# Gated attention, retention and top-3 mixture-of-experts decoder layer over eight batches

A Trainium2 kernel in raw Bass, and a series of changes to it. Each change is traced through the code, then its result is given.

Eight batches of 256 tokens pass through attention in eight steps, one per pair of heads, while the previous batch's projection, retention and routing run inside the same steps. PE accumulates in PSUM banks such as `xb`, `zb`, `ob` and `tb`; ACT takes exponentials and copies, DVE does normalisation, residuals and routing, and Pool builds the retention products and scatters token rows to `xs` by expert. SP then loads each tile's expert weights and token rows, PE runs the two expert products, and Pool scatters the results to `ys`. Semaphores with one running count per batch or per pair order all of it, and `dispatched` adds 16 for each scatter to `xs`. Pool and DVE also wait on counters that they raise themselves, such as `p_chain` and `v_chain`, before they reuse their own results.

## The inputs

The reference program's inputs, by name, type and shape:

~~~text
x: float32 [8, 256, 128]
ctx_1024: float32 [8, 256, 128]
L0_attn_norm_w: float32 [128]
L0_attn_Wq: float32 [128, 1024]
L0_attn_Wkv: float32 [128, 2048]
L0_attn_Wout: float32 [1024, 128]
L0_attn_Wg: float32 [128, 16]
L0_ffn_Wg: float32 [128, 12]
L0_ffn_Wup: float32 [12, 128, 512]
L0_ffn_bup: float32 [12, 512]
L0_ffn_Wdown: float32 [12, 512, 128]
L0_ffn_bdown: float32 [12, 128]
~~~

## The kernel

This version passes the check below. Parts that the changes do not touch are left out, as marked.

~~~python
from contextlib import ExitStack
import numpy as np
import concourse.bass as bass
from concourse import mybir
F32 = mybir.dt.float32
F32R = mybir.dt.float32r
BF16 = mybir.dt.bfloat16
I32 = mybir.dt.int32
ALU = mybir.AluOpType
ACT = mybir.ActivationFunctionType
AX = mybir.AxisListType
P = 128
B, S, D = 8, 256, 128
T = S // P
NT = B * T
H, DH = 16, 64
PAIRS = H // 2
BLOCKS = 3
RH, RD = 16, 8
HALF = RH * RD * RD // 2
E, HID, TOPK = 12, 512, 3
HC = HID // P
N = B * S
SLOTS = 256
HALVES = SLOTS // P
TILES = (N * TOPK + E * (SLOTS - 1)) // SLOTS
EARLY = -(-((B - 2) * S * TOPK - E * (SLOTS - 1)) // SLOTS)
LATE = TILES - EARLY
DEPTH = 6
AHEAD = 4
CAP = N + SLOTS
PAD = S + SLOTS
ROWS = E * CAP + SLOTS
ROW = D + 1
SKIP = 1 << 20
FOUT = 4
SCALE = DH ** -0.5
NEG = -3.0e38
FOUND = 3.0e38
LN_EPS = 1e-5
RMS_EPS = float(np.finfo(np.float32).eps)
MAGIC = float(0x5F3759DF)
MAX8 = 8
LGW = E + MAX8
def retention_tables():
# ... lines 46 to 53 left out
    sign = np.tile([-1.0, 1.0], half)
    out = []
    for s, g in ((scale, decay), (1.0 / scale, 1.0 / decay)):
        for f, w in ((np.cos(angle), np.ones(RD)), (np.sin(angle), sign)):
            t = np.repeat(f.astype(np.float64) * s, 2, axis=1) * w
            out.append((g[:, :, None] * t[:, None, :]).reshape(S, RH * RD))
    return np.stack(out).reshape(4, T, P, D).transpose(2, 0, 1, 3).astype(np.float32).copy()
def bc(ap, dim, n):
    shape = list(ap.shape)
    return ap.unsqueeze(dim).broadcast_to(shape[:dim] + [n] + shape[dim:])
def decoder(nc, x, ctx, norm_w, wq, wkv, wout, wg, f_wg, f_wup, f_bup, f_wdown, f_bdown, tables, out):
    with ExitStack() as stack:
        def sb(name, shape, dt=F32):
            return stack.enter_context(nc.sbuf_tensor(name, shape, dt))
        def bank(name):
            return stack.enter_context(nc.psum_tensor(name, [P, 512], F32))
        def sem(name):
            return stack.enter_context(nc.semaphore(name))
# ... lines 72 to 80 left out
        bup_rows = sb("bup_rows", [E * HC, P])
        w3_all = sb("w3_all", [P, NT, TOPK])
        wqk_hi = sb("wqk_hi", [P, 2, H * DH], F32R)
        wqk_lo = sb("wqk_lo", [P, 2, H * DH], F32R)
# ... lines 85 to 154 left out
        last3 = sb("last3", [P, T, MAX8])
        same = sb("same", [P, T, TOPK, E])
        samew = sb("samew", [P, T, TOPK, E])
        slot_i = sb("slot_i", [P, T, TOPK], I32)
        result_row = sb("result_row", [P, T, TOPK], I32)
        packed = sb("packed", [P, T, TOPK, ROW])
        padding = sb("padding", [P, PAD // P, ROW])
        count = sb("count", [P, E])
# ... lines 163 to 171 left out
        eid = sb("eid", [P, LATE])
        rows = sb("rows", [P, LATE])
        whole = sb("whole", [P, E])
        begun = sb("begun", [P, E])
        ahead = sb("ahead", [P, E])
        used = sb("used", [P, E])
        base = sb("base", [P, E + 1])
        jump = sb("jump", [P, E])
        tau256 = sb("tau256", [P, LATE])
        first_plan = sb("first_plan", [P, 2, EARLY], I32)
        plan = sb("plan", [P, 2, LATE], I32)
        pad_row = sb("pad_row", [P, E], I32)
        wup_sb = sb("wup_sb", [P, DEPTH, HID])
        wdn_sb = sb("wdn_sb", [P, DEPTH, HC, D])
        row_i = sb("row_i", [P, DEPTH, HALVES], I32)
        bup_now = sb("bup_now", [P, DEPTH, HC])
        bdn_now = sb("bdn_now", [P, DEPTH, D])
        xg = sb("xg", [P, DEPTH, HALVES, ROW])
        wup_hi = sb("wup_hi", [P, 2, HID], F32R)
        wup_lo = sb("wup_lo", [P, 2, HID], F32R)
        xgT_hi = sb("xgT_hi", [P, 2, SLOTS], F32R)
        xgT_lo = sb("xgT_lo", [P, 2, SLOTS], F32R)
        hT = sb("hT", [P, 2, HC, SLOTS])
        y_sb = sb("y_sb", [P, DEPTH, HALVES, D])
        y_in = sb("y_in", [P, TOPK * FOUT * D])
        y3 = [a[:, 0:TOPK * FOUT * D].rearrange("p (k n d) -> p k n d", k=TOPK, n=FOUT) for a in (
            wkv_sb, y_in,
            p_sb[:, :, :, :].rearrange("p a h k -> p (a h k)"), pT[:, :, :, :].rearrange("p a h k -> p (a h k)"))]
        spare = sb("spare", [P, 1])
        spare_p = sb("spare_p", [P, 4])
        sc = stack.enter_context(nc.psum_tensor("sc", [P, 3, 512], F32))
        zb = bank("zb")
        tb = [bank("tb_a"), bank("tb_b")]
        ob = bank("ob")
        xb = bank("xb")
        ffn_up = [[sc[:, 0, :], sc[:, 2, :]], tb]
        ffn_T = sc[:, 1, :]
        def state_bank(b, half):
            return ob if b == B - 1 and half else xb
        def ffn_out(n):
            return ob if n > 1 and n % 2 == 0 else zb
        FIRST, OTHERS = slice(0, P), slice(P, H * DH)
        LAST_CHAIN = 3
        def score_bank(w, h):
            return 1 if h else 2 * w
        def score_place(w, h):
            return score_bank(w, h) - w
        ld_x, ld_xs, ld_wq, ld_wk, ld_wv, ld_wo, ld_n, ld_g, ld_tab, ld_ctx, stored = (
            sem(n) for n in ("ld_x", "ld_xs", "ld_wq", "ld_wk", "ld_wv", "ld_wo", "ld_n", "ld_g", "ld_tab", "ld_ctx", "stored"))
        ld_e = [sem(f"ld_e{u}") for u in range(DEPTH)]
        ld_b = [sem(f"ld_b{u}") for u in range(DEPTH)]
        scattered = [sem(f"scattered{u}") for u in range(DEPTH)]
        dispatched, padded, ld_y = sem("dispatched"), sem("padded"), [sem(f"ld_y{c}") for c in range(NT // FOUT)]
        consts = sem("consts")
        consts_v = sem("consts_v")
        tables_ready = sem("tables_ready")
        pe_bup, a_bup, a_wqk = sem("pe_bup"), sem("a_bup"), sem("a_wqk")
        stat1 = sem("stat1")
        pe_S, pe_T, pe_PV, pe_Z, pe_XT, pe_G, pe_V, pe_OUT, pe_RET, pe_XN, pe_LG = (
            sem(n) for n in ("pe_S", "pe_T", "pe_PV", "pe_Z", "pe_XT", "pe_G", "pe_V", "pe_OUT",
                             "pe_RET", "pe_XN", "pe_LG"))
        v_nm, v_split, v_xlo, v_rg, v_norm, v_V, v_x1, v_x2, v_xn2, v_ret, v_xc3, v_xn3, v_lg, v_dl, v_xrn, v_chain = (
            sem(n) for n in ("v_nm", "v_split", "v_xlo", "v_rg", "v_norm", "v_V", "v_x1", "v_x2", "v_xn2", "v_ret", "v_xc3", "v_xn3",
                             "v_lg", "v_dl", "v_xrn", "v_chain"))
        a_P, a_PA, a_qk, a_hi_wv, a_PT, a_V, a_xT, a_xN, a_ge, a_xn3T, a_el = (
            sem(n) for n in ("a_P", "a_PA", "a_qk", "a_hi_wv", "a_PT", "a_V", "a_xT", "a_xN", "a_ge", "a_xn3T", "a_el"))
        p_kv, p_q, p_sum, p_ret, p_pack, p_keep, p_cell, p_chain = (
            sem(n) for n in ("p_kv", "p_q", "p_sum", "p_ret", "p_pack", "p_keep", "p_cell", "p_chain"))
# ... lines 240 to 242 left out
        xs = nc.dram_tensor("tokens_by_expert", (ROWS, ROW), F32, kind="Internal").ap()
        ys = nc.dram_tensor("results_by_token", (TOPK * N, D), F32, kind="Internal").ap()
        def at(b, per, k):
            if isinstance(b, tuple):
                return b[0] * per + (b[1] * per + k)
            return b * per + k
        def wait(eng, s, value):
            if not isinstance(value, int) or value > 0:
                eng.wait_ge(s, value)
        def back(b):
            return (b[0], b[1] - 1) if isinstance(b, tuple) else b - 1
        def after(b):
            return (b[0], b[1] + 1) if isinstance(b, tuple) else b + 1
        def tile_of(b, t):
            return (b[0] * T + (b[1] * T + t)) if isinstance(b, tuple) else b * T + t
        def lagged(cur, prev, s, lag):
            b = cur if s >= lag else prev
            if b is None:
                return None
            return b, (s - lag) % PAIRS
        block = stack.enter_context(nc.Block())
        @block.sync
        def _(sp):
# ... lines 266 to 276 left out
            with sp.Fori(0, B - 1) as i:
                sp.wait_ge(p_kv, i + 1)
                sp.dma_start(ctx_b[:, :, :], ctx_v[bass.ds(i + 1, 1)].rearrange("a p t d -> p (a t) d")).then_inc(ld_ctx, 16)
            dn_v = f_wdown.rearrange("e (c p) d -> e p c d", p=P)
            def load(n, table, k):
# ... lines 282 to 285 left out
                e = sp.value_load(table[0:1, 1, k:k + 1], min_val=0, max_val=E - 1)
                sp.dma_start(wup_sb[:, u, :], f_wup[bass.ds(e, 1)].rearrange("a p n -> p (a n)")).then_inc(ld_e[u], 16)
                sp.dma_start(wdn_sb[:, u, :, :], dn_v[bass.ds(e, 1)].rearrange("a p c d -> p (a c) d")).then_inc(ld_e[u], 16)
                if n == 0:
                    sp.wait_ge(dispatched, (1 + (B - 2) * T * TOPK) * 16)
                if n == EARLY:
                    sp.wait_ge(dispatched, (1 + B * T * TOPK) * 16)
                sp.dma_start(xg[:, u, :, :], xs[bass.ds(r, SLOTS), :].rearrange("(a p) w -> p a w", p=P)).then_inc(ld_e[u], 16)
            sp.wait_ge(v_first, 1)
            for n in range(DEPTH):
                load(n, first_plan, n)
            sp.wait_ge(v_pad, 1)
            with sp.Fori(0, E) as i:
                r = sp.value_load(pad_row[0:1, bass.ds(i, 1)], min_val=0, max_val=E * CAP - PAD)
                sp.dma_start(xs[bass.ds(r, PAD), :].rearrange("(a p) w -> p a w", p=P), padding[:, :, :]).then_inc(padded, 16)
            for n in range(DEPTH, EARLY):
                load(n, first_plan, n)
# ... lines 303 to 305 left out
            for u in range(DEPTH):
                sp.wait_ge(scattered[u], len(range(u, TILES, DEPTH)) * HALVES * 16)
            y_v = ys.rearrange("(k n p) d -> p k n d", k=TOPK, p=P)
            for c in range(NT // FOUT):
                for k in range(TOPK):
                    n = slice(c * FOUT, (c + 1) * FOUT)
                    sp.dma_start(y3[c][:, k, :, :], y_v[:, k, n, :]).then_inc(ld_y[c], 16)
# ... lines 313 to 319 left out
        def _(pool):
# ... lines 321 to 341 left out
            pool.iota(tau[:, :], [[1, LATE]], base=0, channel_multiplier=0, **exact).then_inc(tables_ready, 1)
            pool.iota(result_row[:, :, :], [[P, T], [N, TOPK]], base=0, channel_multiplier=1).then_inc(tables_ready, 1)
            pool.memset(padding[:, :, 0:D], 0.0).then_inc(tables_ready, 1)
            pool.iota(padding[:, :, D:ROW].bitcast(I32), [[0, PAD // P], [0, 1]], base=SKIP, channel_multiplier=0).then_inc(tables_ready, 1)
            pool.affine_select(out=upto[:, :, :], in_=upto[:, :, :], compare_op=ALU.is_ge, fill=0.0, base=0,
                               pattern=[[1, E], [-1, E]], channel_multiplier=0).then_inc(tables_ready, 1)
            pool.wait_ge(tables_ready, 7)
            pool.dma_start(xs[E * CAP:ROWS, :].rearrange("(a p) w -> p a w", p=P), padding[:, 0:SLOTS // P, :]).then_inc(dispatched, 16)
            pool.memset(spare_p[:, :], 0.0).then_inc(p_cell, 1)
            pool.wait_ge(ld_tab, 16)
            pool.wait_ge(v_split, 5)
            LINKS = 3 + 1 + 3
            BASE = 6
            def rotate(b, link0, src, dst, which):
                c, s = tab[:, 2 * which], tab[:, 2 * which + 1]
                def pairs(a):
                    return a.rearrange("p t (n two) -> p t n two", two=2)
                pool.tensor_tensor(kq1[:, :, :], src[:, :, :], c, ALU.mult).then_inc(p_chain, 1)
                for a, o in ((0, 1), (1, 0)):
                    pool.tensor_tensor(pairs(kq2[:, :, :])[:, :, :, a], pairs(src[:, :, :])[:, :, :, o],
                                       pairs(s)[:, :, :, a], ALU.mult).then_inc(p_chain, 1)
                pool.wait_ge(p_chain, at(b, LINKS, BASE + link0 + 3))
                return pool.tensor_tensor(dst[:, :, :], kq1[:, :, :], kq2[:, :, :], ALU.add)
            def outer(b):
                pool.wait_ge(ld_ctx, at(b, 16, 16))
                wait(pool, pe_RET, at(b, 4, 0))
                rotate(b, 0, ctx_b, kt, 1).then_inc(p_chain, 1)
                pool.wait_ge(p_chain, at(b, LINKS, BASE + 4))
                for t in range(T):
                    k = kt[:, t, :].rearrange("p (h d) -> p h d", h=RH)
                    v = ctx_b[:, t, :].rearrange("p (h e) -> p h e", h=RH)
                    o = kv[:, t, :, :].rearrange("p a (h d e) -> p (a h) d e", d=RD, e=RD)
                    ins = pool.tensor_tensor(o, bc(k, 3, RD), bc(v, 2, RD), ALU.mult)
                ins.then_inc(p_kv, 1)
            def retained(b):
                for t in range(T):
                    for half in range(2):
                        pool.wait_ge(v_ret, at(b, 4, 2 * t + half + 1))
                        n = 2 * (2 * t + half)
                        q4, q2 = sum4[:, :, :], sum2[:, :, :]
                        pr = prod[:, half, :].rearrange("p (n d) -> p n d", d=RD)
                        pool.tensor_tensor(q4, pr[:, :, 0:4], pr[:, :, 4:8], ALU.add).then_inc(p_sum, 1)
                        pool.wait_ge(p_sum, at(b, 8, n + 1))
                        pool.tensor_tensor(q2, q4[:, :, 0:2], q4[:, :, 2:4], ALU.add).then_inc(p_sum, 1)
                        pool.wait_ge(p_sum, at(b, 8, n + 2))
                        pool.tensor_tensor(ret[:, t, half * 64:(half + 1) * 64], q2[:, :, 0], q2[:, :, 1], ALU.add).then_inc(p_ret, 1)
            def queries(b):
                pool.wait_ge(v_xn2, at(b, 1, 1))
                rotate(b, 4, xn2, qt, 0).then_inc(p_q, 1)
            def carry(n):
                return pool.tensor_tensor(spare_p[:, n:n + 1], tri[:, 0:1], tri[:, 0:1], ALU.mult)
            def pack(b):
                pool.wait_ge(v_xn3, at(b, 1, 1))
                wait(pool, dispatched, at(b, 16 * T * TOPK, 16))
                carry(0)
                for t in range(T):
                    ins = pool.tensor_copy(packed[:, t, :, 0:D], bc(xn3[:, t, :], 1, TOPK))
                ins.then_inc(p_pack, 1)
            def dispatch(b):
                if b == B - 1:
                    pool.wait_ge(padded, E * 16)
                pool.wait_ge(v_slot, at(b, 1, 1))
                pool.wait_ge(p_pack, at(b, 1, 1))
                carry(1)
                for t in range(T):
                    for k in range(TOPK):
                        pool.indirect_dma_start(
                            out=xs, out_offset=bass.IndirectOffsetOnAxis(ap=slot_i[:, t, k:k + 1], axis=0),
                            in_=packed[:, t, k, :], in_offset=None).then_inc(dispatched, 16)
            def keep(b):
                pool.wait_ge(v_x2, at(b, 1, 1))
                carry(2)
                pool.tensor_copy(x_all[:, bass.ds(tile_of(b, 0), T), :], x2b[:, :, :]).then_inc(p_keep, 1)
            outer(0)
            with pool.Fori(0, B - 2) as i:
                queries((i, 0))
                retained((i, 0))
                keep((i, 0))
                pack((i, 0))
                outer((i, 1))
                dispatch((i, 0))
            queries(B - 2)
            retained(B - 2)
            keep(B - 2)
            outer(B - 1)
            pack(B - 2)
            dispatch(B - 2)
            queries(B - 1)
            retained(B - 1)
            keep(B - 1)
            pack(B - 1)
            dispatch(B - 1)
            for n in range(TILES):
                u = n % DEPTH
                pool.wait_ge(p_cell, n + 1)
                pool.wait_ge(f_y, n + 1)
                carry(3).then_inc(p_cell, 1)
                for a in range(HALVES):
                    pool.indirect_dma_start(
                        out=ys, out_offset=bass.IndirectOffsetOnAxis(ap=row_i[:, u, a:a + 1], axis=0),
                        in_=y_sb[:, u, a, :], in_offset=None,
                        bounds_check=TOPK * N - 1, oob_is_err=False).then_inc(scattered[u], 16)
        @block.scalar
        def _(act):
            act.dma_start(wq_sb[:, :], wq).then_inc(ld_wq, 16)
            act.dma_start(normw_sb[:, :], norm_w.rearrange("(p a) -> p a", a=1)).then_inc(ld_n, 16)
            act.dma_start(wg_sb[:, :], wg).then_inc(ld_g, 16)
            def high_q(c):
                act.activation(wqk_hi[:, 0, c], wq_sb[:, c], ACT.Copy, scale=SCALE).then_inc(a_wqk, 1)
            def high_k(c):
                act.activation(wqk_hi[:, 1, c], wkv_sb[:, c], ACT.Copy).then_inc(a_wqk, 1)
            def xT_out(b):
                act.wait_ge(pe_XT, at(b, 1, 1))
                act.activation(xN[:, :], zb[:, S:2 * S], ACT.Copy, scale=normw_sb[:, 0:1])
                act.activation(xN_hi[:, :], zb[:, S:2 * S], ACT.Copy, scale=normw_sb[:, 0:1]).then_inc(a_xN, 1)
            def next_x(b):
                act.wait_ge(v_xlo, at(b, 1, 1))
                if b != 0:
                    act.wait_ge(pe_Z, at(back(b), PAIRS, PAIRS))
                act.activation(xT_hi[:, :], xN_hi[:, :], ACT.Copy)
                act.activation(xT_lo[:, :], xN_lo[:, :], ACT.Copy).then_inc(a_xT, 1)
            def qk_out(b, s):
                act.wait_ge(pe_Z, at(b, PAIRS, s + 1))
                act.activation(qk[:, :, :].rearrange("p h j -> p (h j)"), zb[:, :], ACT.Copy).then_inc(a_qk, 1)
            def probs(b, s):
                act.wait_ge(v_nm, at(b, PAIRS, s + 1))
                w = s % 2
                for h in (1, 0):
# ... lines 470 to 472 left out
                    act.activation(p_sb[:, w, h, P:3 * P], sc[:, k, 0:S], ACT.Exp, bias=nmx[:, w, 1, n:n + 1],
                                   accum_out=total[:, w, 1, h:h + 1]).then_inc(a_PA if h else a_P, 1)
            def pT_out(b, s):
                act.wait_ge(pe_T, at(b, PAIRS, s + 1))
                wait(act, v_norm, at(b, PAIRS, s - 1))
                for h in range(2):
                    ins = act.activation(pT[:, s % 2, h, :], tb[h][:, :], ACT.Copy)
                ins.then_inc(a_PT, 1)
            def v_out(b, n, src, t, half):
                act.wait_ge(pe_V, at(b, 4, n))
                act.activation(v_sb[:, t, half * 8:half * 8 + 8, 0:DH], src[:, :].rearrange("p (h d) -> p h d", h=8), ACT.Copy).then_inc(a_V, 1)
# ... lines 484 to 542 left out
            def biases(n):
# ... lines 544 to 549 left out
                e = act.value_load(table[0:1, 1, k:k + 1], min_val=0, max_val=E - 1)
                act.dma_start(bup_now[:, u, :], bup_sb[:, bass.ds(e, 1), :].rearrange("p a c -> p (a c)")).then_inc(ld_b[u], 16)
                act.dma_start(bdn_now[:, u, :], f_bdown[bass.ds(e, 1), :].broadcast_to([P, D])).then_inc(ld_b[u], 16)
            def up_high(n):
                u = n % DEPTH
                act.wait_ge(ld_e[u], (n // DEPTH + 1) * 48)
                act.activation(wup_hi[:, n % 2, :], wup_sb[:, u, :], ACT.Copy).then_inc(f_w, 1)
            def tile(n):
                if n + 1 < TILES:
                    up_high(n + 1)
                gelu(n)
                if n + AHEAD < TILES:
                    biases(n + AHEAD)
# ... lines 563 to 576 left out
        def _(pe):
            pe.wait_ge(consts, 1)
            def x_T(b):
                pe.wait_ge(v_xrn, at(b, 1, 1))
                for t in range(T):
                    ins = pe.transpose(zb[:, S + t * P:S + (t + 1) * P], xrn[:, t, :], ident[:, :])
                ins.then_inc(pe_XT, 1)
            def split_product(o, lhs, rhs, last):
                for n, (l, m) in enumerate(((0, 0), (0, 1), (1, 0))):
                    ins = pe.matmul(o, lhs[l], rhs[m], start=(n == 0), stop=(last and n == 2), skip_group_check=True)
                return ins
# ... lines 588 to 604 left out
            def scores(b, s):
                w = s % 2
                wait(pe, a_P, at(b, PAIRS, s - 1))
                if b == 0 and s == 0:
                    pe.wait_ge(consts, 5)
# ... lines 610 to 622 left out
            def turn(b, s):
                pe.wait_ge(a_P, at(b, PAIRS, s + 1))
                wait(pe, a_PT, at(b, PAIRS, s))
                if s == 1:
                    pe.wait_ge(v_V, at(b, 2, 2))
                    pe.wait_ge(a_V, at(b, 2, 2))
                for h in range(2):
                    for k in range(BLOCKS):
                        pe.transpose(tb[h][:, k * P:(k + 1) * P], p_sb[:, s % 2, h, k * P:(k + 1) * P], ident[:, :])
                pe.wait_ge(v_rg, at(b, PAIRS, s + 1))
                for t in range(T):
                    ins = pe.transpose(tb[t][:, BLOCKS * P:], rg[:, s % 2, t, :], ident[:, :])
                ins.then_inc(pe_T, 1)
            def weigh(b, s):
                pe.wait_ge(a_PT, at(b, PAIRS, s + 1))
                wait(pe, v_norm, at(b, PAIRS, s))
                if s == 0:
                    pe.wait_ge(v_V, at(b, 2, 2))
                    pe.wait_ge(a_V, at(b, 2, 2))
                for t in range(T):
                    for h in range(2):
                        ins = pe.matmul(ob[h * DH:(h + 1) * DH, t * P:S], v_sb[:, t, 2 * s + h, :],
                                        pT[:, s % 2, h, t * S:(2 + t) * P], start=(t == 0), stop=(t == 1), skip_group_check=True)
                ins.then_inc(pe_PV, 1)
            def expert_biases():
                pe.wait_ge(ld_wo, 48)
                pe.wait_ge(a_V, 1)
                pe.transpose(xb[:, 0:E * HC], bup_rows[:, :], ident[0:E * HC, 0:E * HC]).then_inc(pe_bup, 1)
            def gates(b, older):
                if older is not None:
                    pe.wait_ge(v_lg, at(older, 1, 1))
                else:
                    pe.wait_ge(ld_g, 16)
                for t in range(T):
                    ins = pe.matmul(xb[:, 32 + t * H:32 + (t + 1) * H], xN[:, t * P:(t + 1) * P], wg_sb[:, :], start=True, stop=True)
                ins.then_inc(pe_G, 1)
            def values(b, prev):
                pe.wait_ge(a_ge, at(b, 1, 1))
                if prev is not None:
                    pe.wait_ge(v_filled, at(prev, 1, 1))
                if b == 0:
                    pe.wait_ge(v_split, 5)
                plan = ((xb, 0, 0), (zb, 1, 1), (tb[0], 0, 1), (tb[1], 1, 0))
                for n, (dst, t, half) in enumerate(plan):
                    if n == 1:
                        pe.wait_ge(a_qk, at(b, PAIRS, 3))
                    if n == 2:
                        pe.wait_ge(a_PT, at(b, PAIRS, 1))
                    c, k = slice(t * P, (t + 1) * P), slice(half * 512, half * 512 + 512)
                    split_product(dst[:, :], (xT_hi[:, c], xT_lo[:, c]), (wv_hi[:, k], wv_lo[:, k]), True).then_inc(pe_V, 1)
            def project(cur, b):
                pe.wait_ge(a_bup, 1)
                if cur is not None:
                    pe.wait_ge(a_V, at(cur, 2, 1))
                else:
                    pe.wait_ge(v_filled, at(b, 1, 1))
                pe.wait_ge(v_norm, at(b, PAIRS, PAIRS))
                for t in range(T):
                    for s in range(PAIRS):
                        ins = pe.matmul(xb[:, t * P:(t + 1) * P], oT[:, s, t, :], wout_sb[:, s, :],
                                        start=(t == 0 and s == 0), stop=(s == PAIRS - 1), skip_group_check=True)
                return ins
            def state(b, t, half):
                n = 2 * t + half
                o = state_bank(b, half)
                if n == 0:
                    pe.wait_ge(v_x1, at(b, 1, 1))
                    pe.wait_ge(p_kv, at(b, 1, 1))
                elif b != B - 1:
                    pe.wait_ge(v_ret, at(b, 4, n))
                elif n > 1:
                    pe.wait_ge(v_ret, at(b, 4, n - 1))
                if t:
                    pe.matmul(o[:, :], ones[:, :], kv[:, 0, half, :], start=True, stop=False)
                pe.matmul(o[:, :], tri[:, :], kv[:, t, half, :], start=(t == 0), stop=True).then_inc(pe_RET, 1)
            def ffn_in(b):
                pe.wait_ge(v_xc3, at(b, 1, 1))
                pe.wait_ge(v_ret, at(b, 4, 4))
                for t in range(T):
                    ins = pe.transpose(xb[:, t * P:(t + 1) * P], xc3[:, t, :], ident[:, :])
                ins.then_inc(pe_XN, 1)
            def logits(b):
                pe.wait_ge(a_xn3T, at(b, 1, 1))
                for t in range(T):
                    ins = pe.matmul(xb[:, t * E:(t + 1) * E], xn3T[:, t * P:(t + 1) * P], fwg_sb[:, :], start=True, stop=True)
                ins.then_inc(pe_LG, 1)
            def counts(cur, b):
                pe.wait_ge(v_hit, at(b, 1, 1))
                if cur is not None:
                    pe.wait_ge(a_ge, at(cur, 1, 1))
                o = [xb[:, 64 + n * E:64 + (n + 1) * E] for n in range(3)]
                pe.matmul(o[0], tri16[:, :], hit16[:, 0, :], start=True, stop=True)
                pe.matmul(o[1], ones16[:, :], hit16[:, 0, :], start=True, stop=False)
                pe.matmul(o[1], tri16[:, :], hit16[:, 1, :], start=False, stop=True)
                pe.matmul(o[2], ones16[:, :], hit16[:, 0, :], start=True, stop=False)
                pe.matmul(o[2], ones16[:, :], hit16[:, 1, :], start=False, stop=True).then_inc(pe_CNT, 1)
            def step(cur, prev, nxt, older, s):
                if cur is not None:
                    scores(cur, s)
                if prev is not None:
                    if s in (4, 5):
                        state(prev, s - 4, 0)
                if cur is not None and s + 1 < PAIRS:
                    qk_of(cur, s + 1, nxt)
                elif cur is not None and nxt is not None:
                    qk_of(nxt, 0, None)
                if cur is not None and s == 0:
                    gates(cur, older)
                if prev is not None and s == 7:
                    ffn_in(prev)
                if (w := lagged(cur, prev, s, 1)) and (cur is not None or s < 1):
                    turn(*w)
                if prev is not None and s == 2:
                    project(cur, prev).then_inc(pe_OUT, 1)
                if prev is not None and s == 7:
                    logits(prev)
                if (w := lagged(cur, prev, s, 2)) and (cur is not None or s < 2):
                    weigh(*w)
                if s == 3 and nxt is not None:
                    pe.wait_ge(a_qk, at(cur, PAIRS, s + 2))
                    x_T(nxt)
                if cur is not None:
                    if s == 1:
                        values(cur, prev)
                if prev is None and s == 3:
                    expert_biases()
                if prev is not None:
                    if s in (4, 5):
                        state(prev, s - 4, 1)
                if older is not None:
                    counts(cur, older)
            def batch(cur, prev, nxt):
                for s in range(1, PAIRS):
                    step(cur, prev, nxt, None, s)
                step(nxt, cur, None, prev, 0)
            x_T(0)
            qk_of(0, 0, None)
            step(0, None, 1, None, 0)
# ... lines 761 to 765 left out
            def turn_tokens(n):
                u = n % DEPTH
                pe.wait_ge(ld_e[u], (n // DEPTH + 1) * 48)
                wait(pe, f_xg, n)
                for a in range(HALVES):
                    ins = pe.transpose(ffn_T[:, a * P:(a + 1) * P], xg[:, u, a, 0:D], ident[:, :])
                ins.then_inc(f_T, 1)
            def up(n):
                pe.wait_ge(f_xg, n + 1)
                wait(pe, f_gelu, 2 * (n - 1))
                for k in range(HC):
                    c = slice(k * P, (k + 1) * P)
                    ins = split_product(ffn_up[n % 2][k // 2][:, (k % 2) * SLOTS:(k % 2 + 1) * SLOTS],
                                        (wup_hi[:, n % 2, c], wup_lo[:, n % 2, c]),
                                        (xgT_hi[:, n % 2, :], xgT_lo[:, n % 2, :]), True)
                    if k % 2:
                        ins.then_inc(f_up, 1)
            def down(n):
                u = n % DEPTH
                pe.wait_ge(f_gelu, 2 * (n + 1))
                wait(pe, f_y, n if n == 1 else n - 1)
                if n == 2:
                    pe.wait_ge(v_ret, B * 4)
                for a in range(HALVES):
                    for k in range(HC):
                        ins = pe.matmul(ffn_out(n)[:, a * D:(a + 1) * D], hT[:, n % 2, k, a * P:(a + 1) * P],
                                        wdn_sb[:, u, k, :], start=(k == 0), stop=(k == HC - 1))
                ins.then_inc(f_dn, 1)
            b = B - 1
            turn(b, PAIRS - 1)
            weigh(b, PAIRS - 2)
            counts(None, b - 1)
            weigh(b, PAIRS - 1)
            turn_tokens(0)
            project(None, b).then_inc(pe_OUT, 1)
            up(0)
            turn_tokens(1)
            state(b, 0, 0)
            state(b, 0, 1)
            down(0)
            up(1)
            turn_tokens(2)
            state(b, 1, 0)
            state(b, 1, 1)
            down(1)
            up(2)
            turn_tokens(3)
            ffn_in(b)
            logits(b)
            down(2)
            counts(None, b)
            for n in range(LAST_CHAIN, TILES):
                if n + 1 < TILES:
                    turn_tokens(n + 1)
                up(n)
                if n > LAST_CHAIN:
                    down(n - 1)
            down(TILES - 1)
        @block.vector
        def _(dve):
            dve.memset(ones[:, :], 1.0).then_inc(consts_v, 1)
            dve.memset(base[:, E:E + 1], float(E * CAP))
            dve.memset(lg[:, :, E:LGW], NEG).then_inc(consts_v, 1)
            dve.memset(pick[:, :, TOPK:MAX8], NEG).then_inc(consts_v, 1)
            dve.memset(ones16[:, :], 1.0).then_inc(consts_v, 1)
            dve.wait_ge(tables_ready, 8)
# ... lines 832 to 841 left out
            def link1(ins):
                n1[0] += 1
                ins.then_inc(stat1, 1)
                dve.wait_ge(stat1, n1[0])
            def first_stats(a, z):
                for n in range(a, z):
                    ins = dve.bn_stats(st6[:, n, :], x_all[:, n, :])
                return ins
            def first_moments(a, z):
                for n in range(a, z):
                    ins = dve.bn_aggr(mv[:, n, :], st6[:, n, :])
                return ins
            def first_scale(a, z):
                link1(dve.tensor_scalar(ms[:, a:z], mv[:, a:z, 1], 1.0 + RMS_EPS, LN_EPS * RMS_EPS, ALU.mult, ALU.add))
                rsqrt(link1, rs1[:, a:z], ms[:, a:z], z - a)
# ... lines 857 to 860 left out
            CHAIN = 50
            sent = [0]
            def chain(i=None):
                def link(ins, carry=False):
                    sent[0] += 1
                    ins.then_inc(v_chain, 1)
                    dve.wait_ge(v_chain, sent[0] if i is None else i * CHAIN + sent[0])
                    if carry:
                        dve.memset(spare[:, :], 0.0)
                return link
            def norm_in(b):
                wait(dve, pe_XT, at(b, 1, 0))
                for t in range(T):
                    n = tile_of(b, t)
                    ins = dve.tensor_scalar(xrn[:, t, :], x_all[:, bass.ds(n, 1), :].rearrange("p a d -> p (a d)"),
                                            mv[:, bass.ds(n, 1), 0], rs1[:, bass.ds(n, 1)], ALU.subtract, ALU.mult)
                ins.then_inc(v_xrn, 1)
            def maxima(b, s):
                dve.wait_ge(pe_S, at(b, PAIRS, s + 1))
                w = s % 2
                dve.tensor_reduce(nmx[:, w, 0, :], sc[:, w:w + 2, S:S + P], AX.X, ALU.max, negate=True)
                dve.tensor_reduce(nmx[:, w, 1, :], sc[:, w:w + 2, 0:S], AX.X, ALU.max, negate=True).then_inc(v_nm, 1)
            def x_low(b):
                dve.wait_ge(a_xN, at(b, 1, 1))
                dve.tensor_tensor(xN_lo[:, :], xN[:, :], xN_hi[:, :], ALU.subtract).then_inc(v_xlo, 1)
            def ratio(b, s, link):
                if s == 0:
                    dve.wait_ge(a_ge, at(b, 1, 1))
                    link(dve.tensor_scalar(gate1[:, :, :], gexp[:, :, :], 1.0, None, ALU.add))
                    link(dve.reciprocal(gate[:, :, :], gate1[:, :, :]))
                dve.wait_ge(a_P, at(b, PAIRS, s + 1))
                link(dve.reciprocal(rr[:, :, :], total[:, s % 2, :, :]))
                dve.tensor_tensor(rg[:, s % 2, :, :].rearrange("p t (h d) -> p t h d", h=2), bc(rr[:, :, :], 3, DH),
                                  bc(gate[:, :, 2 * s:2 * s + 2], 3, DH), ALU.mult).then_inc(v_rg, 1)
            def scale_out(b, s):
                dve.wait_ge(pe_PV, at(b, PAIRS, s + 1))
                dve.tensor_tensor(oT[:, s, :, :], ob[:, 0:S].rearrange("p (t i) -> p t i", t=T),
                                  pT[:, s % 2, :, BLOCKS * P:], ALU.mult).then_inc(v_norm, 1)
            def v_out(b, n, src, t, half):
                dve.wait_ge(pe_V, at(b, 4, n))
                dve.tensor_copy(v_sb[:, t, half * 8:half * 8 + 8, 0:DH], src[:, :].rearrange("p (h d) -> p h d", h=8)).then_inc(v_V, 1)
            def centre(link, src, dst):
                for t in range(T):
                    ins = dve.bn_stats(bst[:, t, :], src[:, t, :])
                link(ins, carry=True)
                for t in range(T):
                    ins = dve.bn_aggr(bmv[:, t, :], bst[:, t, :])
# ... lines 908 to 911 left out
            def deviation(link, dst):
                link(dve.tensor_scalar(dst[:, :], bmv[:, :, 1], LN_EPS, None, ALU.add))
                rsqrt(link, dst[:, :], dst[:, :], T)
            def first_residual(b, link):
                dve.wait_ge(pe_OUT, at(b, 1, 1))
                ins = dve.tensor_tensor(x1b[:, :, :], x_all[:, bass.ds(tile_of(b, 0), T), :],
                                        xb[:, 0:S].rearrange("p (t d) -> p t d", t=T), ALU.add)
                ins.then_inc(v_x1, 1)
                dve.wait_ge(v_x1, at(b, 1, 1))
                centre(link, x1b, xn2).then_inc(v_xn2, 1)
# ... lines 922 to 932 left out
            def second_residual(b, link):
                dve.wait_ge(p_ret, at(b, 4, 4))
                for t in range(T):
                    ins = dve.scalar_tensor_tensor(x2b[:, t, :], ret[:, t, :], brs[:, t:t + 1], x1b[:, t, :], ALU.mult, ALU.add)
                ins.then_inc(v_x2, 1)
                dve.wait_ge(v_x2, at(b, 1, 1))
                centre(link, x2b, xc3).then_inc(v_xc3, 1)
            def scale_third():
                for t in range(T):
                    ins = dve.tensor_scalar(xn3[:, t, :], xc3[:, t, :], brs3[:, t:t + 1], None, ALU.mult)
                ins.then_inc(v_xn3, 1)
# ... lines 944 to 953 left out
            def choose(link):
                link(dve.tensor_copy(pick[:, :, 0:TOPK], top[:, :, 0:TOPK]), carry=True)
                for t in range(T):
                    ins = dve.match_replace(rep[:, t, :], pick[:, t, :], lg[:, t, :], FOUND)
                link(ins)
                dve.tensor_single_scalar(hit16[:, :, :], rep[:, :, 0:E], FOUND, ALU.is_equal).then_inc(v_hit, 1)
                link(dve.tensor_single_scalar(hit[:, :, :], rep[:, :, 0:E], FOUND, ALU.is_equal))
# ... lines 961 to 971 left out
            def route_c(b, link):
                dve.wait_ge(v_filled, at(b, 1, 2))
                dve.memset(spare[:, :], 0.0)
                for t in range(T):
                    ins = dve.max(last3[:, t, :], slot1[:, t, :])
                wait(dve, dispatched, at(b, 16 * T * TOPK, 16))
                link(ins)
                dve.tensor_scalar(slot_i[:, :, :], last3[:, :, 0:TOPK], -1.0, None, ALU.add)
                link(dve.tensor_tensor(same[:, :, :, :], bc(slot1[:, :, :], 2, TOPK), bc(last3[:, :, 0:TOPK], 3, E), ALU.is_equal))
                dve.tensor_copy(packed[:, :, :, D].bitcast(I32), result_row[:, :, :]).then_inc(v_slot, 1)
                link(dve.tensor_tensor(samew[:, :, :, :], same[:, :, :, :], bc(cwb[:, :, :], 2, TOPK), ALU.mult))
                dve.tensor_scalar(result_row[:, :, :], result_row[:, :, :], float(S), None, ALU.add)
                link(dve.tensor_reduce(w3_all[:, bass.ds(tile_of(b, 0), T), :], samew[:, :, :, :], AX.X, ALU.add))
            def step(cur, prev, nxt, older, s, link):
                if (w := lagged(cur, prev, s, 1)) and (cur is not None or s < 1):
# ... lines 987 to 1019 left out
            def batch(cur, prev, nxt, link):
                for s in range(2, PAIRS):
                    step(cur, prev, nxt, None, s, link)
                    if s == 2 and nxt is not None:
                        norm_in(nxt)
                for s in range(2):
                    step(nxt, cur, None, prev, s, link)
            def low_q(c):
                dve.scalar_tensor_tensor(wqk_lo[:, 0, c], wq_sb[:, c], SCALE, wqk_hi[:, 0, c], ALU.mult, ALU.subtract).then_inc(v_split, 1)
            def low_k(c):
                dve.tensor_tensor(wqk_lo[:, 1, c], wkv_sb[:, c], wqk_hi[:, 1, c], ALU.subtract).then_inc(v_split, 1)
# ... lines 1031 to 1056 left out
            M = N // SLOTS
            def tile_ends(link, todo):
                link(dve.tensor_tensor(uptot[:, :, :], upto[:, :, :], bc(todo, 1, E), ALU.mult))
                link(dve.tensor_reduce(ends[:, :], uptot[:, :, :], AX.X, ALU.add))
            def tile_rows(link, total, n, table):
# ... lines 1062 to 1066 left out
                dve.tensor_reduce(eid[:, 0:n], past[:, 0:n, :], AX.X, ALU.add)
                link(dve.tensor_reduce(rows[:, 0:n], moved[:, 0:n, :], AX.X, ALU.add))
                dve.tensor_scalar(table[:, 1, :], eid[:, 0:n], float(E - 1), None, ALU.min)
                link(dve.tensor_tensor(rows[:, 0:n], rows[:, 0:n], tau256[:, 0:n], ALU.add))
# ... lines 1071 to 1102 left out
            def results(n):
                u = n % DEPTH
                dve.wait_ge(f_dn, n + 1)
                dve.tensor_tensor(y_sb[:, u, :, :], ffn_out(n)[:, 0:HALVES * D].rearrange("p (a d) -> p a d", a=HALVES),
                                  bc(bdn_now[:, u, :], 1, HALVES), ALU.add).then_inc(f_y, 1)
# ... lines 1108 to 1145 left out
            def linkp(ins):
                fin[0] += 1
                ins.then_inc(v_fin, 1)
                dve.wait_ge(v_fin, fin[0])
            dve.wait_ge(p_keep, B)
            for c in range(NT // FOUT):
                dve.wait_ge(ld_y[c], 16 * TOPK)
                for k in range(TOPK):
                    for n in range(c * FOUT, (c + 1) * FOUT):
# ... lines 1155 to 1159 left out
_INS = ['x', 'ctx_1024', 'L0_attn_norm_w', 'L0_attn_Wq', 'L0_attn_Wkv', 'L0_attn_Wout', 'L0_attn_Wg', 'L0_ffn_Wg',
        'L0_ffn_Wup', 'L0_ffn_bup', 'L0_ffn_Wdown', 'L0_ffn_bdown']
def kernel(**inputs):
# ... lines 1163 to 1169 left out
    for name, a in arrays.items():
        args.append(nc.dram_tensor(name, a.shape, mybir.dt.from_np(a.dtype), kind="ExternalInput").ap())
    args.append(nc.dram_tensor("out_0", (B, S, D), F32, kind="ExternalOutput").ap())
# ... lines 1173 to 1176 left out
~~~

## The check

Each version is built for the chip and then run in the instruction-level simulator with its race detector on. The run must end, and the outputs must be finite and agree with the reference within bounds. A version can fail by a data race (a PSUM bank conflict among them), a semaphore race, a deadlock, NaN or inf, wrong values, a read of memory that it has not written, or a refusal by the build. The simulator fills memory that was never written with NaN and refuses most reads of bytes that still belong to an earlier tile.

## Change 1, to the kernel above

This one passes the check and is taken as given; a later change starts from it.

~~~diff
--- before.py
+++ after.py
@@ -198,7 +198,7 @@
             wkv_sb, y_in,
             p_sb[:, :, :, :].rearrange("p a h k -> p (a h k)"), pT[:, :, :, :].rearrange("p a h k -> p (a h k)"))]
         spare = sb("spare", [P, 1])
-        spare_p = sb("spare_p", [P, 4])
+        spare_p = sb("spare_p", [P, 3 + T * TOPK])
         sc = stack.enter_context(nc.psum_tensor("sc", [P, 3, 512], F32))
         zb = bank("zb")
         tb = [bank("tb_a"), bank("tb_b")]
@@ -397,17 +397,20 @@
                 for t in range(T):
                     ins = pool.tensor_copy(packed[:, t, :, 0:D], bc(xn3[:, t, :], 1, TOPK))
                 ins.then_inc(p_pack, 1)
-            def dispatch(b):
+            def dispatch(b, pace=None):
                 if b == B - 1:
                     pool.wait_ge(padded, E * 16)
                 pool.wait_ge(v_slot, at(b, 1, 1))
                 pool.wait_ge(p_pack, at(b, 1, 1))
                 carry(1)
-                for t in range(T):
-                    for k in range(TOPK):
-                        pool.indirect_dma_start(
-                            out=xs, out_offset=bass.IndirectOffsetOnAxis(ap=slot_i[:, t, k:k + 1], axis=0),
-                            in_=packed[:, t, k, :], in_offset=None).then_inc(dispatched, 16)
+                for n in range(T * TOPK):
+                    if pace is not None and n:
+                        pace(n)
+                        carry(3 + n)
+                    t, k = divmod(n, TOPK)
+                    pool.indirect_dma_start(
+                        out=xs, out_offset=bass.IndirectOffsetOnAxis(ap=slot_i[:, t, k:k + 1], axis=0),
+                        in_=packed[:, t, k, :], in_offset=None).then_inc(dispatched, 16)
             def keep(b):
                 pool.wait_ge(v_x2, at(b, 1, 1))
                 carry(2)
@@ -670,15 +673,15 @@
                         pe.wait_ge(a_PT, at(b, PAIRS, 1))
                     c, k = slice(t * P, (t + 1) * P), slice(half * 512, half * 512 + 512)
                     split_product(dst[:, :], (xT_hi[:, c], xT_lo[:, c]), (wv_hi[:, k], wv_lo[:, k]), True).then_inc(pe_V, 1)
-            def project(cur, b):
+            def project(cur, b, pairs):
                 pe.wait_ge(a_bup, 1)
                 if cur is not None:
                     pe.wait_ge(a_V, at(cur, 2, 1))
                 else:
                     pe.wait_ge(v_filled, at(b, 1, 1))
                 pe.wait_ge(v_norm, at(b, PAIRS, PAIRS))
-                for t in range(T):
-                    for s in range(PAIRS):
+                for s in pairs:
+                    for t in range(T):
                         ins = pe.matmul(xb[:, t * P:(t + 1) * P], oT[:, s, t, :], wout_sb[:, s, :],
                                         start=(t == 0 and s == 0), stop=(s == PAIRS - 1), skip_group_check=True)
                 return ins
@@ -733,7 +736,9 @@
                 if (w := lagged(cur, prev, s, 1)) and (cur is not None or s < 1):
                     turn(*w)
                 if prev is not None and s == 2:
-                    project(cur, prev).then_inc(pe_OUT, 1)
+                    project(cur, prev, range(0, PAIRS // 2))
+                if prev is not None and s == 3:
+                    project(cur, prev, range(PAIRS // 2, PAIRS)).then_inc(pe_OUT, 1)
                 if prev is not None and s == 7:
                     logits(prev)
                 if (w := lagged(cur, prev, s, 2)) and (cur is not None or s < 2):
@@ -797,7 +802,7 @@
             counts(None, b - 1)
             weigh(b, PAIRS - 1)
             turn_tokens(0)
-            project(None, b).then_inc(pe_OUT, 1)
+            project(None, b, range(PAIRS)).then_inc(pe_OUT, 1)
             up(0)
             turn_tokens(1)
             state(b, 0, 0)
~~~

## Change 2, on top of change 1

This one passes the check and is taken as given; later changes start from it.

~~~diff
--- before.py
+++ after.py
@@ -422,7 +422,15 @@
                 keep((i, 0))
                 pack((i, 0))
                 outer((i, 1))
-                dispatch((i, 0))
+                def pace(n):
+                    cur = (i, 2)
+                    if n in (1, 4):
+                        pool.wait_ge(v_nm, at(cur, PAIRS, 3 + n // 4))
+                    if n in (2, 5):
+                        pool.wait_ge(a_P, at(cur, PAIRS, 3 + n // 4))
+                    if n == 3:
+                        pool.wait_ge(v_norm, at(cur, PAIRS, 1))
+                dispatch((i, 0), pace)
             queries(B - 2)
             retained(B - 2)
             keep(B - 2)
~~~

## Change 3, on top of change 2

~~~diff
--- before.py
+++ after.py
@@ -404,9 +404,8 @@
                 pool.wait_ge(p_pack, at(b, 1, 1))
                 carry(1)
                 for n in range(T * TOPK):
-                    if pace is not None and n:
+                    if pace is not None:
                         pace(n)
-                        carry(3 + n)
                     t, k = divmod(n, TOPK)
                     pool.indirect_dma_start(
                         out=xs, out_offset=bass.IndirectOffsetOnAxis(ap=slot_i[:, t, k:k + 1], axis=0),
~~~

The carry between a pace wait and its scatter is removed, and pace is also called for n equal to 0. Two things are to be checked: whether an indirect_dma_start may directly follow a pace wait with no Pool instruction between them, and whether carry(1) alone orders all six scatters after the writes of slot_i and packed.

`pace` consists of waits alone: `v_nm` for n of 1 and 4, `a_P` for 2 and 5, `v_norm` for 3. For n equal to 0 it does nothing. The Trainium skill (DMA: Bandwidth & Descriptors) says that a semaphore wait is served on the issuing sequencer before a DMA is dispatched. The kernel relies on this in `pool.wait_ge(tables_ready, 7)` followed by `pool.dma_start`, and SP does so with the loop-dependent `sp.wait_ge(p_kv, i + 1)`. A scatter may therefore follow its wait directly. The removed carries raised no semaphore, and the wait counts are those of the version it starts from, so no new blocking arises.

The waits for `v_slot` and `p_pack` at b + 1 stand ahead of `carry(1)`, and all six scatters follow on the same queue, so each is issued with `slot_i` and `packed` complete. The next writers of both wait for `dispatched` at 16 + 96·(b + 1). Column 1 of `spare_p` is written once per batch, with the `p_chain` waits of `queries` between. Every access is ordered and the values are unchanged.

Verdict: it passes the check.

Result: the version passed the check.

## Change 4, on top of change 2

~~~diff
--- before.py
+++ after.py
@@ -198,7 +198,7 @@
             wkv_sb, y_in,
             p_sb[:, :, :, :].rearrange("p a h k -> p (a h k)"), pT[:, :, :, :].rearrange("p a h k -> p (a h k)"))]
         spare = sb("spare", [P, 1])
-        spare_p = sb("spare_p", [P, 3 + T * TOPK])
+        spare_p = sb("spare_p", [P, 4])
         sc = stack.enter_context(nc.psum_tensor("sc", [P, 3, 512], F32))
         zb = bank("zb")
         tb = [bank("tb_a"), bank("tb_b")]
@@ -406,7 +406,7 @@
                 for n in range(T * TOPK):
                     if pace is not None and n:
                         pace(n)
-                        carry(3 + n)
+                        carry(1)
                     t, k = divmod(n, TOPK)
                     pool.indirect_dma_start(
                         out=xs, out_offset=bass.IndirectOffsetOnAxis(ap=slot_i[:, t, k:k + 1], axis=0),
@@ -681,15 +681,15 @@
                         pe.wait_ge(a_PT, at(b, PAIRS, 1))
                     c, k = slice(t * P, (t + 1) * P), slice(half * 512, half * 512 + 512)
                     split_product(dst[:, :], (xT_hi[:, c], xT_lo[:, c]), (wv_hi[:, k], wv_lo[:, k]), True).then_inc(pe_V, 1)
-            def project(cur, b, pairs):
+            def project(cur, b, rows):
                 pe.wait_ge(a_bup, 1)
                 if cur is not None:
                     pe.wait_ge(a_V, at(cur, 2, 1))
                 else:
                     pe.wait_ge(v_filled, at(b, 1, 1))
                 pe.wait_ge(v_norm, at(b, PAIRS, PAIRS))
-                for s in pairs:
-                    for t in range(T):
+                for t in rows:
+                    for s in range(PAIRS):
                         ins = pe.matmul(xb[:, t * P:(t + 1) * P], oT[:, s, t, :], wout_sb[:, s, :],
                                         start=(t == 0 and s == 0), stop=(s == PAIRS - 1), skip_group_check=True)
                 return ins
@@ -744,9 +744,9 @@
                 if (w := lagged(cur, prev, s, 1)) and (cur is not None or s < 1):
                     turn(*w)
                 if prev is not None and s == 2:
-                    project(cur, prev, range(0, PAIRS // 2))
+                    project(cur, prev, (0,))
                 if prev is not None and s == 3:
-                    project(cur, prev, range(PAIRS // 2, PAIRS)).then_inc(pe_OUT, 1)
+                    project(cur, prev, (1,)).then_inc(pe_OUT, 1)
                 if prev is not None and s == 7:
                     logits(prev)
                 if (w := lagged(cur, prev, s, 2)) and (cur is not None or s < 2):
@@ -810,7 +810,7 @@
             counts(None, b - 1)
             weigh(b, PAIRS - 1)
             turn_tokens(0)
-            project(None, b, range(PAIRS)).then_inc(pe_OUT, 1)
+            project(None, b, range(T)).then_inc(pe_OUT, 1)
             up(0)
             turn_tokens(1)
             state(b, 0, 0)
~~~

The projection is split by token row instead of by head pair, and the paced scatters reuse carry(1) with spare_p back at four columns. Two things are to be checked: whether row 1, issued a step later without start, finds its xb columns with clear written-bits, and whether successive carry(1) writes to one spare_p column are ordered by a semaphore.

Row 0's first matmul has `start` set and covers 128 partitions, so it clears the written-bits of the whole `xb` bank. Row 0 then sets columns 0 to 127; until the call in step 3 `weigh` writes `ob`, `turn` writes `tb`, and `scores` and `qk_of` produce what `maxima` and `qk_out` read from `sc` and `zb`. Row 1 finds columns 128 to 255 clear and overwrites. Its operand is unprotected, though: `weigh(cur, 0)` in step 2 raises `pe_PV`, on which `scale_out` refills `oT[:, 0]` for the next batch. That can damage numbers, which are compared only after the run.

In the first loop trip `carry(1)` writes column 1 of `spare_p` and raises nothing. For n = 1 `pace` waits on DVE's `v_nm`, and `carry(1)` writes the column again. The newest Pool completion Pool has waited for is the last add of `rotate` in `outer((i, 1))`; two outer products and the first `carry(1)` come after it. The two writes are unordered, and this data race ends the run first. By the Trainium skill (GPSIMD Engine Reference) each core takes its own partitions in order, so on a chip this pair of writes would do no harm.

Verdict: it fails with a data race.

Result: the version failed with a data race.

~~~text
RaceCondition: Single-core race (core 0)
WRITE(spare_p) without proper synchronization with prior op WRITE(spare_p) which is Pool instruction #60, but this WRITE is only synchronized with Pool instructions through #57.
Prior Instruction I-1329 :  PL TensorTensor wait:S[p_pack]>=R[Pool_tmp_1225] out=[dt.float32@spare_p_set+1:[[4, 128], [1, 1]]] in=[dt.float32@tri_set:[[128, 128], [1, 1]], dt.float32@tri_set:[[128, 128], [1, 1]]] op=AluOpType.mult 
Current Instruction I-1336 :  PL TensorTensor wait:S[v_nm]>=R[Pool_tmp_1333] out=[dt.float32@spare_p_set+1:[[4, 128], [1, 1]]] in=[dt.float32@tri_set:[[128, 128], [1, 1]], dt.float32@tri_set:[[128, 128], [1, 1]]] op=AluOpType.mult 
~~~

## Change 5, on top of change 2

~~~diff
--- before.py
+++ after.py
@@ -406,7 +406,7 @@
                 for n in range(T * TOPK):
                     if pace is not None and n:
                         pace(n)
-                        carry(3 + n)
+                        carry(1)
                     t, k = divmod(n, TOPK)
                     pool.indirect_dma_start(
                         out=xs, out_offset=bass.IndirectOffsetOnAxis(ap=slot_i[:, t, k:k + 1], axis=0),
~~~

The carry after each pace wait now writes column 1 of spare_p instead of a column of its own. Two things are to be checked: whether each write of that column is ordered, by a semaphore wait, after the previous carry(1) write, and whether every indirect_dma_start still comes after the pace wait placed ahead of it.

`carry(n)` writes `spare_p[:, n:n + 1]`, and in `dispatch` it has no `then_inc`, so it raises no semaphore of its own. In the first trip of the Pool loop, `carry(1)` after the `p_pack` wait writes column 1. Scatter 0 follows, then `pace(1)` waits on `v_nm`, and `carry(1)` writes column 1 again. `v_nm` is raised by DVE's `maxima`, which waits only on PE's `pe_S` and hears nothing of that carry. The newest Pool completion that Pool itself has waited for is the final add of `rotate` inside `outer((i, 1))`, through `p_chain`. After it come two outer products and the first `carry(1)`, all uncovered. The two writes of column 1 are unordered, which the race detector refuses.

Each scatter does stand behind its `pace` wait on the Pool queue, so that place holds.

On a chip each Q7 core handles its own partitions of both instructions in order, both write the same product, and nothing reads `spare_p`. Only the checker's rule is broken, yet the data race fails the version.

Verdict: it fails with a data race.

Result: the version failed with a data race.

~~~text
RaceCondition: Single-core race (core 0)
WRITE(spare_p) without proper synchronization with prior op WRITE(spare_p) which is Pool instruction #60, but this WRITE is only synchronized with Pool instructions through #57.
Prior Instruction I-1329 :  PL TensorTensor wait:S[p_pack]>=R[Pool_tmp_1225] out=[dt.float32@spare_p_set+1:[[9, 128], [1, 1]]] in=[dt.float32@tri_set:[[128, 128], [1, 1]], dt.float32@tri_set:[[128, 128], [1, 1]]] op=AluOpType.mult 
Current Instruction I-1336 :  PL TensorTensor wait:S[v_nm]>=R[Pool_tmp_1333] out=[dt.float32@spare_p_set+1:[[9, 128], [1, 1]]] in=[dt.float32@tri_set:[[128, 128], [1, 1]], dt.float32@tri_set:[[128, 128], [1, 1]]] op=AluOpType.mult 
~~~
